# A change to a kernel

A Trainium2 kernel in raw Bass for eight cores. Each change is traced through the code before it is run; then its result is given, and at the end why.

## The inputs

From the reference program:

~~~python
kernel_name = 'mk_seq_postln_d1_jaxref_1024_a9e519'
def setup_inputs(seed: int = 0):
    np.random.seed(seed)
    _w = jnp.asarray
    def _L0_attn_setup():
        import jax, jax.numpy as jnp
        import numpy as np
        key = jax.random.key(seed)
        kx, kf = jax.random.split(key)
        x = jax.random.normal(kx, (4, 8192, 1024), dtype=jnp.float32)
        filt = jax.random.normal(kf, (2048,), dtype=jnp.float32)
        return {'x': x, 'filt': filt}
    _L0_attn_in = _L0_attn_setup()
    def _L0_ffn_setup():
        import jax, jax.numpy as jnp
        import numpy as np
        TOP_K = 2
        NUM_EXPERTS = 8
        B, T, H, F = (4, 2048, 1024, 4096)
        key = jax.random.key(seed)
        ks = jax.random.split(key, 6)
        s_in = 1.0 / np.sqrt(H)
        s_ff = 1.0 / np.sqrt(F)
        return {'x': jax.random.normal(ks[0], (B, T, H), dtype=jnp.float32), 'router_w': jax.random.normal(ks[1], (NUM_EXPERTS, H), dtype=jnp.float32) * s_in, 'router_b': jax.random.normal(ks[2], (NUM_EXPERTS,), dtype=jnp.float32) * 0.01, 'gate_w': jax.random.normal(ks[3], (NUM_EXPERTS, F, H), dtype=jnp.float32) * s_in, 'up_w': jax.random.normal(ks[4], (NUM_EXPERTS, F, H), dtype=jnp.float32) * s_in, 'down_w': jax.random.normal(ks[5], (NUM_EXPERTS, H, F), dtype=jnp.float32) * s_ff}
    _L0_ffn_in = _L0_ffn_setup()
    _d = {
        "L0_attn_x": _L0_attn_in["x"],
        "L0_attn_filt": _L0_attn_in["filt"],
        "L0_ffn_router_w": _L0_ffn_in["router_w"],
        "L0_ffn_router_b": _L0_ffn_in["router_b"],
        "L0_ffn_gate_w": _L0_ffn_in["gate_w"],
        "L0_ffn_up_w": _L0_ffn_in["up_w"],
        "L0_ffn_down_w": _L0_ffn_in["down_w"],
    }
    _x0 = _d["L0_attn_x"]
    _d["L0_attn_x"] = jax.random.normal(jax.random.fold_in(jax.random.key(seed), 1), (16, 2048, 1024), dtype=_x0.dtype)
    del _x0
    return _d
~~~

## The kernel

This version passes the check below. Parts that the changes do not touch are left out, as marked.

~~~python
import numpy as np
import ml_dtypes
import concourse.bass as bass
import concourse.mybir as mybir
from concourse.ap import AP
from concourse.bass_utils import run_bass_kernel_spmd
from contextlib import ExitStack
F32 = mybir.dt.float32
BF16 = mybir.dt.bfloat16
I32 = mybir.dt.int32
AF = mybir.ActivationFunctionType
ALU = mybir.AluOpType
AX = mybir.AxisListType
D = 1024
T = 2048
BPC = 2
TOK = BPC * T
NKT = T // 128
NLT = BPC * NKT
NE = 8
FF = 4096
DC = D // 128
EPS = 1e-5
NT = 71
GT = 12
NG = 6
NTG = [12, 12, 12, 12, 12, 11]
NWL = 4
KS = 4
NFO = 8
NPH = 3 * NFO
RING = 3
SLOTB = 8192
NXS = 6
REG = TOK
NRT = 8
NRB = NLT // NRT
NX32 = 6
NYS = 24
TBW = 2 * NRB + 3 + 36 + 2 * KS + 3
TBE = TBW + 7
CW8, CE4, CKK, CEI, CJ, CGM, CJP, CPH = 0, 8, 16, 48, 56, 128, 200, 272
NCONST = 296
ORDER = [(0, NKT - 1 - i) for i in range(8)] \
    + [(b, (7 if b == 0 else NKT - 1) - i) for i in range(8) for b in range(BPC)] \
    + [(1, 7 - i) for i in range(8)]
def tok_tile(l):
    return ORDER[l][0] * NKT + ORDER[l][1]
def t_use_h(g, fo, j):
    if g == 0 and fo == 0:
        return j + min(2 * j + 5, GT)
    return GT + sum(96 + NTG[i + 1] for i in range(g)) + 12 * fo + j
def t_use_x(g, t):
    return t + max(0, (t - 3) // 2) if g == 0 else t_use_h(g - 1, NFO - 1, 11) + 1 + t
def gu_before(g, fo, v):
    return sum(2 * NFO * NTG[i] for i in range(g)) + 2 * NTG[g] * fo + v
def pair_last(g, j):
    return (j // 6) * NTG[g] + min(2 * (j % 6) + 1, NTG[g] - 1)
def phase_at(pn, k):
    g, ph = divmod(pn, NPH)
    fo, c = divmod(ph, 3)
    if c == 2:
        return True, gu_before(g, fo, 2 * NTG[g] * k // NWL)
    return False, gu_before(g, fo, c * NTG[g] + NTG[g] * k // NWL)
def phase_end(pn):
    g, ph = divmod(pn, NPH)
    fo, c = divmod(ph, 3)
    if c == 2:
        return True, gu_before(g, fo, 2 * NTG[g])
    return False, gu_before(g, fo, (c + 1) * NTG[g])
def build_nc():
    nc = bass.Bass("TRN2", target_bir_lowering=False)
    x_in = nc.dram_tensor("x", [TOK, D], F32, kind="ExternalInput")
    mt_in = nc.dram_tensor("mt", [128, T], F32, kind="ExternalInput")
    idn_in = nc.dram_tensor("idn", [128, 128], BF16, kind="ExternalInput")
    ones_in = nc.dram_tensor("ones", [128, 128], BF16, kind="ExternalInput")
    tri_in = nc.dram_tensor("tri", [128, 128], BF16, kind="ExternalInput")
    cst_in = nc.dram_tensor("cst", [128, NCONST], F32, kind="ExternalInput")
    rwt_in = nc.dram_tensor("rwt", [128, DC * NE], F32, kind="ExternalInput")
    rbb_in = nc.dram_tensor("rbb", [128, NE], F32, kind="ExternalInput")
    wall = nc.dram_tensor("wall", [NE * NPH * 128, 4096], F32, kind="ExternalInput")
    yout = nc.dram_tensor("yout", [TOK, D], F32, kind="ExternalOutput")
    y1d = nc.dram_tensor("y1d", [TOK, D], F32, kind="Internal")
    xs = nc.dram_tensor("xs", [NE * REG, D // 2], I32, kind="Internal")
    ys = nc.dram_tensor("ys", [NT * 128, D], F32, kind="Internal")
    TE, VE, SC, GP, SY = nc.tensor, nc.vector, nc.scalar, nc.gpsimd, nc.sync
    with ExitStack() as st:
        def sem(name):
            return st.enter_context(nc.semaphore(name))
        def sb(stack, name, cols, dt):
            return stack.enter_context(nc.sbuf_tensor(name, [128, cols], dt))
# ... lines 92 to 120 left out
        tb = sem("tb")
        xg_ld = [sem(f"xg_ld{s}") for s in range(NXS)]
        w_ld = [sem(f"w_ld{s}") for s in range(RING)]
        stg_set = sem("stg_set")
# ... lines 125 to 127 left out
        t_mm = sem("t_mm")
        t_ev = sem("t_ev")
        dn_mm = sem("dn_mm")
        acc_done = sem("acc_done")
        ys_st = sem("ys_st")
        ga_ld = [sem(f"ga_ld{s}") for s in range(3)]
        gb_ld = [sem(f"gb_ld{s}") for s in range(3)]
        yr_ld = [sem(f"yr_ld{s}") for s in range(3)]
        f1_done = sem("f1_done")
        f2_done = sem("f2_done")
        st2_done = sem("st2_done")
        mv2_done = sem("mv2_done")
        sd2_done = sem("sd2_done")
        rs2_done = sem("rs2_done")
        o_done = sem("o_done")
        y_out = [sem(f"y_out{s}") for s in range(3)]
        p0 = st.enter_context(nc.psum_tensor("p0", [128, 512], F32))
        p1 = st.enter_context(nc.psum_tensor("p1", [128, 512], F32))
        p2 = st.enter_context(nc.psum_tensor("p2", [128, 512], F32))
        pt = [st.enter_context(nc.psum_tensor(f"pt{i}", [128, 1024], BF16)) for i in range(2)]
        p5 = st.enter_context(nc.psum_tensor("p5", [128, 512], F32))
        p6 = st.enter_context(nc.psum_tensor("p6", [128, 512], F32))
        p7 = st.enter_context(nc.psum_tensor("p7", [128, 512], F32))
        mixb = [p0, p1, p2]
        lgb = [p5, p6]
        gub = [p0, p1, p2]
        dnb = [p5, p6, p7]
        idn = sb(st, "idn_sb", 128, BF16)
        cst = sb(st, "cst_sb", NCONST, F32)
        epsc = sb(st, "epsc", 1, F32)
        g1 = sb(st, "g1", NLT, F32)
        g2 = sb(st, "g2", NLT, F32)
        ps1 = sb(st, "ps1", NLT, I32)
        ps2 = sb(st, "ps2", NLT, I32)
        xidx = sb(st, "xidx", 72, I32)
        sltb = sb(st, "sltb", 72, I32)
        widx = sb(st, "widx", NG * KS * NPH, I32)
        ring = sb(st, "ring", RING * KS * SLOTB // 2, BF16)
        stg = [sb(st, f"stg{s}", D, BF16) for s in range(NXS)]
        xs_rows = GP.alloc_register("xs_rows")
        w_rows = GP.alloc_register("w_rows")
        ys_rows = GP.alloc_register("ys_rows")
        GP.reg_mov(xs_rows, NE * REG - 1)
        GP.reg_mov(w_rows, NE * NPH * 128 - 1)
        GP.reg_mov(ys_rows, NT * 128 - 1)
        def cc(off, n):
            return cst[:, off:off + n]
        with ExitStack() as sm:
            mt = sb(sm, "mt_sb", T, BF16)
            ones = sb(sm, "ones_sb", 128, BF16)
            tri = sb(sm, "tri_sb", 128, BF16)
            rw32 = sb(sm, "rw32", DC * NE, F32)
# ... lines 180 to 200 left out
            oh1 = sb(sm, "oh1", NLT * NE, F32)
            oh2 = sb(sm, "oh2", NLT * NE, F32)
# ... lines 203 to 206 left out
            pos1 = sb(sm, "pos1", NLT, F32)
            pos2 = sb(sm, "pos2", NLT, F32)
# ... lines 209 to 235 left out
            ez = sb(sm, "ez", NG * KS, F32)
            off8 = sb(sm, "off8", NE, F32)
            tk2 = sb(sm, "tk2", NLT * NE, F32)
            add1 = sb(sm, "add1", NLT, F32)
            add2 = sb(sm, "add2", NLT, F32)
            def xbf(b, kb, c0=0, n=D):
                return ring[:, (b * NKT + kb) * D + c0:(b * NKT + kb) * D + c0 + n]
            def yhi(l, c0=0, n=D):
                k = l % NYS
                if k < NKT:
                    return ring[:, (BPC * NKT + k) * D + c0:(BPC * NKT + k) * D + c0 + n]
                return yhx[k - NKT][:, c0:c0 + n]
            def v8(buf, n=NRT):
                return buf.rearrange("p (t e) -> p t e", e=NE)
            def col(ap):
                return ap.rearrange("p (t o) -> p t o", o=1)
            def over_t(ap, n):
                return ap.rearrange("p (o e) -> p o e", o=1).broadcast_to([128, n, NE])
            def over_e(ap, n):
                return col(ap).broadcast_to([128, n, NE])
            def a_sync():
                def x32_load(l):
                    SY.dma_start(
                        out=x32[l % NX32][:, :],
                        in_=AP(x_in, tok_tile(l) * 128 * D, [[D, 128], [1, D]])
                    ).then_inc(x32_in[l % NX32], 16)
                x32_load(0)
                x32_load(1)
                x32_load(2)
                SY.dma_start(out=idn[:, :], in_=idn_in.ap()).then_inc(const_in, 16)
                SY.dma_start(out=ones[:, :], in_=ones_in.ap()).then_inc(const_in, 16)
                SY.dma_start(out=tri[:, :], in_=tri_in.ap()).then_inc(const_in, 16)
                SY.dma_start(out=cst[:, :], in_=cst_in.ap()).then_inc(const_in, 16)
                SY.dma_start(out=rw32[:, :], in_=rwt_in.ap()).then_inc(const_in, 16)
                SY.dma_start(out=rb[:, :], in_=rbb_in.ap()).then_inc(const_in, 16)
                for l in range(3, NX32):
                    x32_load(l)
                for l in range(NLT):
                    if l + NX32 < NLT:
                        SY.wait_ge(r1_add, 2 * l + 2)
                        SY.wait_ge(xbf_done, l + 1)
                        x32_load(l + NX32)
                    SY.wait_ge(y1_done, l + 1)
                    SY.dma_start(
                        out=AP(y1d, tok_tile(l) * 128 * D, [[D, 128], [1, D]]),
                        in_=y1w[l % 4][:, :]).then_inc(y1_st[l % 4], 16)
                for s in range(4):
                    SY.wait_ge(y1_st[s], 16 * NLT // 4)
            def a_gpsimd():
                GP.dma_start(out=mt[:, :], in_=mt_in.ap()).then_inc(mt_ld, 16)
                for s in range(NXS):
                    GP.memset(stg[s][:, :], 0.0).then_inc(stg_set)
                def scatter(q):
                    GP.wait_ge(pos_done, q + 1)
                    GP.wait_ge(yhi_done, NRT * q + NRT)
                    for l in range(NRT * q, NRT * q + NRT):
                        if l + NRT + 6 < NLT:
                            GP.wait_ge(y1_done, l + NRT + 6)
                        GP.indirect_dma_start(
                            out=xs.ap(),
                            out_offset=bass.IndirectOffsetOnAxis(
                                ap=pos1i[:, l:l + 1], axis=0),
                            in_=yhi(l).bitcast(I32), in_offset=None,
                            bounds_check=xs_rows, oob_is_err=False
                        ).then_inc(xs_st[q], 16)
                        GP.indirect_dma_start(
                            out=xs.ap(),
                            out_offset=bass.IndirectOffsetOnAxis(
                                ap=pos2i[:, l:l + 1], axis=0),
                            in_=yhi(l).bitcast(I32), in_offset=None,
                            bounds_check=xs_rows, oob_is_err=False
                        ).then_inc(xs_st[q], 16)
                for q in range(NRB):
                    scatter(q)
# ... lines 310 to 389 left out
                def cast(l):
                    b, k = ORDER[l]
                    SC.wait_ge(x32_in[l % NX32], 16 * (l // NX32 + 1))
                    SC.activation(xbf(b, k), x32[l % NX32][:, :],
                                  AF.Copy).then_inc(xbf_done)
# ... lines 395 to 422 left out
            def a_vector():
                VE.memset(macc[:, 0:NE], 0.0).then_inc(macc_done)
                VE.memset(epsc[:, :], EPS).then_inc(eps_set)
                def split():
                    VE.wait_ge(const_in, 16 * 6)
                    rx = rwx[:, :].rearrange("p (c e) -> p c e", e=2 * NE)
                    VE.tensor_copy(out=rx[:, :, 0:NE], in_=v8(rw32[:, :])).then_inc(rw_split)
                    VE.wait_ge(rw_split, 1)
                    VE.tensor_tensor(out=rx[:, :, NE:2 * NE], in0=v8(rw32[:, :]),
                                     in1=rx[:, :, 0:NE], op=ALU.subtract).then_inc(rw_split)
                def norm_stats(l):
                    S, Y = l % 2, l % 4
# ... lines 435 to 452 left out
                def norm_apply(l):
                    S, Y = l % 2, l % 4
                    VE.wait_ge(sd1_done, l + 1)
                    VE.reciprocal(out=rsd[S][:, :], in_=sdv[S][:, :]).then_inc(rs1_done)
                    VE.wait_ge(rs1_done, l + 1)
                    VE.tensor_scalar(out=y1w[Y][:, :], in0=y1w[Y][:, :],
                                     scalar1=mv[S][:, 0:1], scalar2=rsd[S][:, :],
                                     op0=ALU.subtract, op1=ALU.mult).then_inc(y1_done)
                def low(l):
                    VE.wait_ge(y1_done, l + 1)
                    VE.wait_ge(yhi_done, l + 1)
                    if l >= 2:
                        VE.wait_ge(yt_mm, 2 * (l - 2) + 2)
                    VE.tensor_tensor(out=ylo[l % 2][:, :], in0=y1w[l % 4][:, :], in1=yhi(l),
                                     op=ALU.subtract).then_inc(ylo_done)
                RT = 16
# ... lines 469 to 564 left out
            def tables():
# ... lines 566 to 622 left out
                VE.tensor_tensor(out=ten[:, :], in0=ten[:, :], in1=lst[:, :],
                                 op=ALU.add).then_inc(tb)
                jb = col(cc(CJ, 72)).broadcast_to([128, 72, NE])
                VE.tensor_tensor(out=v8(sa[:, :]), in0=jb, in1=over_t(tbs[:, :], 72),
# ... lines 627 to 639 left out
                VE.wait_ge(tb, b + 23)
                VE.reduce_sum(out=col(exj[:, 1:73]), in_=v8(tm[:, :]), axis=AX.X).then_inc(tb)
                VE.reduce_sum(out=col(kbj[:, :]), in_=v8(sa[:, :]), axis=AX.X).then_inc(tb)
                VE.wait_ge(tb, b + 25)
                VE.tensor_tensor(out=v8(tm[:, :]), in0=v8(sel[:, :]), in1=over_t(cnt[:, :], 72),
# ... lines 645 to 647 left out
                VE.scalar_tensor_tensor(out=rkj[:, :], in0=kbj[:, :], scalar=-128.0,
                                        in1=cc(CJP, 72), op0=ALU.mult,
                                        op1=ALU.add).then_inc(tb)
                VE.wait_ge(tb, b + 28)
                VE.reduce_sum(out=col(cj[:, :]), in_=v8(tm[:, :]), axis=AX.X).then_inc(tb)
                VE.tensor_tensor(out=nq[:, :], in0=nq[:, :], in1=cc(CGM, 72),
                                 op=ALU.mult).then_inc(tb)
                VE.wait_ge(tb, b + 30)
                VE.tensor_tensor_scan(out=sl[:, :], data0=cc(CGM, 72), data1=nq[:, :],
                                      initial=0.0, op0=ALU.mult, op1=ALU.add).then_inc(tb)
                VE.tensor_tensor(out=oob[:, :], in0=rkj[:, :], in1=cj[:, :],
                                 op=ALU.is_ge).then_inc(tb)
                VE.wait_ge(tb, b + 32)
                VE.scalar_tensor_tensor(out=rkj[:, :], in0=exj[:, 1:73], scalar=float(REG),
                                        in1=rkj[:, :], op0=ALU.mult, op1=ALU.add).then_inc(tb)
                VE.tensor_scalar(out=sltb[:, :], in0=sl[:, :], scalar1=float(SLOTB), scalar2=None,
                                 op0=ALU.mult).then_inc(tb)
                VE.tensor_scalar(out=exj[:, 1:73], in0=exj[:, 1:73], scalar1=1.0, scalar2=None,
                                 op0=ALU.add).then_inc(tb)
                VE.wait_ge(tb, b + 35)
                VE.scalar_tensor_tensor(out=xidx[:, :], in0=oob[:, :], scalar=100000.0,
                                        in1=rkj[:, :], op0=ALU.mult, op1=ALU.add).then_inc(tb)
                n = b + 36
                esv = es[:, :].rearrange("p (g k) -> p g k", k=KS)
                for k in range(KS):
# ... lines 673 to 677 left out
                    VE.reduce_max(out=esv[:, :, k:k + 1],
                                  in_=esx[:, :].rearrange("p (g j) -> p g j", j=GT),
                                  axis=AX.X).then_inc(tb)
                    n += 2
                VE.wait_ge(tb, n)
# ... lines 683 to 685 left out
                VE.scalar_tensor_tensor(out=eb[:, :], in0=es[:, :], scalar=float(NPH * 128),
                                        in1=ez[:, :], op0=ALU.mult, op1=ALU.add).then_inc(tb)
                VE.wait_ge(tb, n + 2)
                VE.tensor_tensor(
# ... lines 690 to 692 left out
                    in1=cc(CPH, NPH).rearrange("p (o h) -> p o h", o=1)
                        .broadcast_to([128, NG * KS, NPH]), op=ALU.add).then_inc(tb)
                VE.scalar_tensor_tensor(out=off8[:, :], in0=tbs[:, :], scalar=128.0,
                                        in1=cc(CE4, NE), op0=ALU.mult,
                                        op1=ALU.subtract).then_inc(tb)
                VE.wait_ge(tb, n + 4)
                for oh, ad, pf, pi in ((oh1, add1, pos1, ps1), (oh2, add2, pos2, ps2)):
                    VE.wait_ge(tb, n + 4)
                    VE.tensor_tensor(out=v8(tk2[:, :]), in0=v8(oh[:, :]),
                                     in1=over_t(off8[:, :], NLT), op=ALU.mult).then_inc(tb)
                    VE.wait_ge(tb, n + 5)
                    VE.reduce_sum(out=col(ad[:, :]), in_=v8(tk2[:, :]), axis=AX.X).then_inc(tb)
                    VE.wait_ge(tb, n + 6)
                    VE.tensor_tensor(out=pi[:, :], in0=pf[:, :], in1=ad[:, :],
                                     op=ALU.add).then_inc(tb)
                    n += 3
            a_sync()
            a_gpsimd()
            a_tensor()
            a_scalar()
            a_vector()
        with ExitStack() as sf:
            xT = sb(sf, "xT", DC * GT * 128, BF16)
            hT = sb(sf, "hT", 4 * GT * 128, BF16)
            acc = [sb(sf, f"acc{t}", D, F32) for t in range(GT)]
            sil = [sb(sf, f"sil{s}", 256, F32) for s in range(4)]
            hs = [sb(sf, f"hs{s}", 512, BF16) for s in range(3)]
            ring_at = nc.lookup_mloc(ring).addr
            xTv = xT[:, :].rearrange("p (c k) -> p c k", k=GT * 128)
            hTv = hT[:, :].rearrange("p (c k) -> p c k", k=GT * 128)
            def b_gpsimd():
                def x_gather(g, t):
                    n = g * GT + t
                    if n >= NXS:
                        gp, tp = divmod(n - NXS, GT)
                        GP.wait_ge(t_mm, t_use_x(gp, tp) + 1)
                    GP.indirect_dma_start(
                        out=stg[n % NXS][:, :].bitcast(I32), out_offset=None, in_=xs.ap(),
                        in_offset=bass.IndirectOffsetOnAxis(ap=xidx[:, n:n + 1], axis=0),
                        bounds_check=xs_rows, oob_is_err=False
                    ).then_inc(xg_ld[n % NXS], 16)
                def w_load(pn, k):
                    g, ph = divmod(pn, NPH)
                    if pn >= RING:
                        down, n = phase_end(pn - RING)
                        if k == 0 and down:
                            GP.wait_ge(dn_mm, n)
                        elif k == 0:
                            GP.wait_ge(gu_mm, n)
                        else:
                            down, n = phase_at(pn - RING + 1, k)
                            GP.wait_ge(dn_mm if down else gu_mm, n)
                    i = (g * KS + k) * NPH + ph
                    at = (pn % RING) * KS * 4096 + k * 4096
                    GP.indirect_dma_start(
                        out=ring[:, at:at + 4096],
                        out_offset=None, in_=wall.ap(),
                        in_offset=bass.IndirectOffsetOnAxis(ap=widx[:, i:i + 1], axis=0),
                        bounds_check=w_rows, oob_is_err=False
                    ).then_inc(w_ld[pn % RING], 16)
                GP.wait_ge(tb, TBW)
                GP.wait_ge(mix_mm, 2 * NLT)
                for k in range(NWL):
                    w_load(0, k)
                GP.wait_ge(stg_set, NXS)
                for q in range(NRB):
                    GP.wait_ge(xs_st[q], 2 * NRT * 16)
                for t in range(NXS):
                    x_gather(0, t)
                GP.wait_ge(mix_mm, 2 * NLT)
                for k in range(NWL):
                    w_load(1, k)
                for t in range(NXS, GT):
                    x_gather(0, t)
                for g in range(NG):
                    for ph in range(NPH):
                        pn = g * NPH + ph
                        for k in range(NWL if pn > 1 else 0):
                            w_load(pn, k)
                            if g > 0 and ph == 1:
                                for t in range(NXS, NTG[g]):
                                    if 2 * (t - NXS) * NWL // 24 == k:
                                        x_gather(g, t)
                        if g + 1 < NG and ph == 6:
                            for t in range(NXS):
                                x_gather(g + 1, t)
            def b_sync():
                for g in range(NG):
                    for t in range(NTG[g]):
                        SY.wait_ge(acc_done, gu_before(g, NFO - 1, 2 * t + 2))
                        SY.dma_start(
                            out=AP(ys, (g * GT + t) * 128 * D, [[D, 128], [1, D]]),
                            in_=acc[t][:, :]).then_inc(ys_st, 16)
                SY.wait_ge(ys_st, 16 * NT)
            def b_tensor():
                slot = [[TE.alloc_register(f"slot{p}_{t}") for t in range(GT)] for p in range(2)]
# ... lines 789 to 793 left out
                def w_ap(i):
                    return ring[:, bass.ds((wrow[i] - ring_at) // 2, 512)]
                def x_transposes(g, t):
                    n = g * GT + t
                    k = t_use_x(g, t)
                    TE.wait_ge(xg_ld[n % NXS], 16 * (n // NXS + 1))
                    if k >= 2:
                        TE.wait_ge(t_ev, k - 1)
                    for dc in range(DC):
                        tr = TE.transpose(pt[k % 2][:, dc * 128:(dc + 1) * 128],
                                          stg[n % NXS][:, dc * 128:(dc + 1) * 128], idn[:, :])
                    tr.then_inc(t_mm)
                def h_transposes(g, fo, j):
                    c, i = divmod(j, 6)
                    k = t_use_h(g, fo, j)
                    hp = (g * NFO + fo) * 12 + j
                    n = min(2, NTG[g] - 2 * i)
                    TE.wait_ge(hm_done, gu_before(g, fo, pair_last(g, j) + 1))
                    TE.wait_ge(t_ev, k - 1)
                    for s in range(2):
                        for u in range(n):
                            tr = TE.transpose(
                                pt[k % 2][:, s * 256 + u * 128:s * 256 + (u + 1) * 128],
                                hs[hp % 3][:, u * 256 + s * 128:u * 256 + (s + 1) * 128],
                                idn[:, :])
                    tr.then_inc(t_mm)
                def gate_up(g, fo, v):
                    c, t = divmod(v, NTG[g])
# ... lines 822 to 824 left out
                    if t == 0:
                        TE.wait_ge(w_ld[pn % RING], 64 * (pn // RING + 1))
                    if fo == 0 and c == 0:
                        TE.wait_ge(t_ev, t_use_x(g, t) + 1)
                    if n >= 3:
                        TE.wait_ge(hm_done, n - 2)
# ... lines 831 to 837 left out
                def down(g, fo, w):
# ... lines 839 to 842 left out
                    if w == 0:
                        TE.wait_ge(w_ld[pn % RING], 64 * (pn // RING + 1))
                    TE.wait_ge(t_ev, t_use_h(g, fo, 6 + t // 2) + 1)
                    if m >= 3:
# ... lines 847 to 853 left out
                    mm.then_inc(dn_mm)
                TE.wait_ge(tb, TBW)
                for t in range(GT):
                    TE.reg_load(slot[0][t], sltb[0:1, t:t + 1])
# ... lines 858 to 880 left out
            def b_scalar():
                def x_evict(g, t):
                    k = t_use_x(g, t)
                    SC.wait_ge(t_mm, k + 1)
                    SC.activation(xTv[:, :, t * 128:(t + 1) * 128],
                                  pt[k % 2][:, :].rearrange("p (c k) -> p c k", k=128),
                                  AF.Copy).then_inc(t_ev)
                def h_evict(g, fo, j):
                    c, i = divmod(j, 6)
                    k = t_use_h(g, fo, j)
                    n = min(2, NTG[g] - 2 * i)
                    SC.wait_ge(t_mm, k + 1)
                    SC.activation(
                        hTv[:, 2 * c:2 * c + 2, i * 256:i * 256 + n * 128],
                        pt[k % 2][:, 0:512].rearrange("p (s k) -> p s k", k=256)[:, :, 0:n * 128],
                        AF.Copy).then_inc(t_ev)
                for s in range(4):
                    SC.wait_ge(y1_st[s], 16 * NLT // 4)
                SC.wait_ge(tb, TBE)
                x_evict(0, 0)
                x_evict(0, 1)
# ... lines 902 to 923 left out
                            for t in range(NTG[g + 1]):
                                x_evict(g + 1, t)
            def b_vector():
                for g in range(NG):
                    nt = NTG[g]
                    for fo in range(NFO):
                        for v in range(2 * nt):
                            n = gu_before(g, fo, v)
                            c, t = divmod(v, nt)
                            j = c * 6 + t // 2
                            hp = (g * NFO + fo) * 12 + j
                            VE.wait_ge(sil_done, n + 1)
                            if hp >= 3:
                                gp, rem = divmod(hp - 3, NFO * 12)
                                VE.wait_ge(t_mm, t_use_h(gp, rem // 12, rem % 12) + 1)
                            VE.tensor_tensor(out=hs[hp % 3][:, (t % 2) * 256:(t % 2 + 1) * 256],
                                             in0=sil[n % 4][:, :], in1=gub[n % 3][:, 256:512],
                                             op=ALU.mult).then_inc(hm_done)
                        for w in range(2 * nt):
                            t, dh = divmod(w, 2)
                            m = gu_before(g, fo, w)
                            av = acc[t][:, dh * 512:(dh + 1) * 512]
                            VE.wait_ge(dn_mm, m + 1)
                            if fo == 0:
                                if g > 0:
                                    VE.wait_ge(ys_st, 16 * g * GT)
                                VE.tensor_copy(out=av, in_=dnb[m % 3][:, :]).then_inc(acc_done)
                            else:
                                VE.wait_ge(acc_done, gu_before(g, fo - 1, w) + 1)
                                VE.tensor_tensor(out=av, in0=dnb[m % 3][:, :], in1=av,
                                                 op=ALU.add).then_inc(acc_done)
            b_gpsimd()
            b_sync()
# ... lines 957 to 960 left out
        with ExitStack() as sz:
# ... lines 962 to 966 left out
            mv2 = [sb(sz, f"mv2_{s}", 2, F32) for s in range(2)]
            sd2 = [sb(sz, f"sd2_{s}", 1, F32) for s in range(2)]
            rs2 = [sb(sz, f"rs2_{s}", 1, F32) for s in range(2)]
            def c_gpsimd():
                for l in range(NLT):
                    S = l % 3
                    if l >= 3:
                        GP.wait_ge(f1_done, l - 2)
                    GP.indirect_dma_start(
                        out=ga[S][:, :], out_offset=None, in_=ys.ap(),
                        in_offset=bass.IndirectOffsetOnAxis(ap=ps1[:, l:l + 1], axis=0),
                        bounds_check=ys_rows, oob_is_err=False).then_inc(ga_ld[S], 16)
                    if l >= 3:
                        GP.wait_ge(f2_done, l - 2)
                    GP.indirect_dma_start(
                        out=gb[S][:, :], out_offset=None, in_=ys.ap(),
                        in_offset=bass.IndirectOffsetOnAxis(ap=ps2[:, l:l + 1], axis=0),
                        bounds_check=ys_rows, oob_is_err=False).then_inc(gb_ld[S], 16)
            def c_sync():
                for l in range(NLT + 3):
                    if l < NLT:
                        if l >= 3:
                            SY.wait_ge(o_done, l - 2)
                        SY.dma_start(
                            out=yr[l % 3][:, :],
                            in_=AP(y1d, tok_tile(l) * 128 * D, [[D, 128], [1, D]])
                        ).then_inc(yr_ld[l % 3], 16)
                    if l >= 3:
                        k = l - 3
                        SY.wait_ge(o_done, k + 1)
                        SY.dma_start(
                            out=AP(yout, tok_tile(k) * 128 * D, [[D, 128], [1, D]]),
                            in_=ob[k % 3][:, :]).then_inc(y_out[k % 3], 16)
                for s in range(3):
                    SY.wait_ge(y_out[s], 16 * ((NLT - s + 2) // 3))
            def c_scalar():
                for l in range(NLT):
                    SC.wait_ge(mv2_done, l + 1)
                    if l >= 2:
                        SC.wait_ge(rs2_done, l - 1)
                    SC.activation(sd2[l % 2][:, :], mv2[l % 2][:, 1:2], AF.Sqrt,
                                  bias=epsc[:, :]).then_inc(sd2_done)
            def c_vector():
                def combine(l):
                    S, H = l % 3, l % 2
                    VE.wait_ge(ga_ld[S], 16 * (l // 3 + 1))
                    VE.wait_ge(yr_ld[S], 16 * (l // 3 + 1))
                    VE.scalar_tensor_tensor(out=yr[S][:, :], in0=ga[S][:, :],
                                            scalar=g1[:, l:l + 1], in1=yr[S][:, :],
                                            op0=ALU.mult, op1=ALU.add).then_inc(f1_done)
                    VE.wait_ge(gb_ld[S], 16 * (l // 3 + 1))
                    VE.wait_ge(f1_done, l + 1)
                    VE.scalar_tensor_tensor(out=yr[S][:, :], in0=gb[S][:, :],
                                            scalar=g2[:, l:l + 1], in1=yr[S][:, :],
                                            op0=ALU.mult, op1=ALU.add).then_inc(f2_done)
                    VE.wait_ge(f2_done, l + 1)
                    VE.bn_stats(st2[H][:, 0:6], yr[S][:, 0:512]).then_inc(st2_done)
                    VE.bn_stats(st2[H][:, 6:12], yr[S][:, 512:1024]).then_inc(st2_done)
                    VE.wait_ge(st2_done, 2 * l + 2)
                    VE.bn_aggr(mv2[H][:, :], st2[H][:, :]).then_inc(mv2_done)
                def norm(l):
                    S, H = l % 3, l % 2
                    VE.wait_ge(sd2_done, l + 1)
                    VE.reciprocal(out=rs2[H][:, :], in_=sd2[H][:, :]).then_inc(rs2_done)
                    VE.wait_ge(rs2_done, l + 1)
                    if l >= 3:
                        VE.wait_ge(y_out[S], 16 * (l // 3))
                    VE.tensor_scalar(out=ob[S][:, :], in0=yr[S][:, :],
                                     scalar1=mv2[H][:, 0:1], scalar2=rs2[H][:, :],
                                     op0=ALU.subtract, op1=ALU.mult).then_inc(o_done)
                for l in range(NLT):
                    combine(l)
                    if l >= 1:
                        norm(l - 1)
                norm(NLT - 1)
# ... lines 1042 to 1058 left out
    idn = np.eye(128, dtype=np.float32).astype(ml_dtypes.bfloat16)
# ... lines 1060 to 1063 left out
    cst = np.zeros((128, NCONST), dtype=np.float32)
# ... lines 1065 to 1103 left out
~~~

## The check

Each version is built for the chip and then run in the instruction-level simulator with its race detector on. The run must end, and the outputs must be finite and agree with the reference within bounds. A version can fail by a data race, a semaphore race, a deadlock, NaN or inf, wrong values, a read of memory that it has not written, or a refusal by the build. The simulator fills memory that was never written with NaN and refuses most reads of bytes that still belong to an earlier tile.

## Change 1, to the kernel above

~~~diff
--- before.py
+++ after.py
@@ -35,10 +35,12 @@
 REG = TOK
 NRT = 8
 NRB = NLT // NRT
+LATE = (NG - 1) * GT * 128
+NEB = 5
 NX32 = 6
 NYS = 24
 TBW = 2 * NRB + 3 + 36 + 2 * KS + 3
-TBE = TBW + 7
+TBE = TBW + 17
 CW8, CE4, CKK, CEI, CJ, CGM, CJP, CPH = 0, 8, 16, 48, 56, 128, 200, 272
 NCONST = 296
 ORDER = [(0, NKT - 1 - i) for i in range(8)] \
@@ -68,6 +70,16 @@
     if c == 2:
         return True, gu_before(g, fo, 2 * NTG[g])
     return False, gu_before(g, fo, (c + 1) * NTG[g])
+def early_at(fo, v):
+    for i in range(4):
+        a = (4 + 5 * i, 6 + 5 * i) if fo == 0 else (1 + 6 * i, 3 + 6 * i)
+        if v in a:
+            return 4 * fo + i, a.index(v)
+    return None
+EARLY_LD = {(0, 0, 0): 0, (0, 0, 2): 1, (0, 0, 3): 2, (0, 1, 1): 3}
+EARLY_LD.update({(fo, c, k): 4 * fo + i for fo in range(1, NFO)
+                 for i, (c, k) in ((1, (0, 1)), (2, (0, 3)), (3, (1, 1)))})
+EARLY_LD.update({(fo - 1, 1, 3): 4 * fo for fo in range(1, NFO)})
 def build_nc():
     nc = bass.Bass("TRN2", target_bir_lowering=False)
     x_in = nc.dram_tensor("x", [TOK, D], F32, kind="ExternalInput")
@@ -130,6 +142,13 @@
         dn_mm = sem("dn_mm")
         acc_done = sem("acc_done")
         ys_st = sem("ys_st")
+        ey_ld = [sem(f"ey_ld{s}") for s in range(2)]
+        ea_ld = [sem(f"ea_ld{s}") for s in range(2)]
+        eb_ld = [sem(f"eb_ld{s}") for s in range(2)]
+        e1_done = sem("e1_done")
+        e2_done = sem("e2_done")
+        ez_st = [sem(f"ez_st{s}") for s in range(2)]
+        gab_set = sem("gab_set")
         ga_ld = [sem(f"ga_ld{s}") for s in range(3)]
         gb_ld = [sem(f"gb_ld{s}") for s in range(3)]
         yr_ld = [sem(f"yr_ld{s}") for s in range(3)]
@@ -139,6 +158,7 @@
         mv2_done = sem("mv2_done")
         sd2_done = sem("sd2_done")
         rs2_done = sem("rs2_done")
+        nm2_done = sem("nm2_done")
         o_done = sem("o_done")
         y_out = [sem(f"y_out{s}") for s in range(3)]
         p0 = st.enter_context(nc.psum_tensor("p0", [128, 512], F32))
@@ -153,26 +173,35 @@
         gub = [p0, p1, p2]
         dnb = [p5, p6, p7]
         idn = sb(st, "idn_sb", 128, BF16)
-        cst = sb(st, "cst_sb", NCONST, F32)
         epsc = sb(st, "epsc", 1, F32)
         g1 = sb(st, "g1", NLT, F32)
         g2 = sb(st, "g2", NLT, F32)
+        g1e = sb(st, "g1e", NLT, F32)
+        g2e = sb(st, "g2e", NLT, F32)
+        g1l = sb(st, "g1l", NLT, F32)
+        g2l = sb(st, "g2l", NLT, F32)
+        ps1l = sb(st, "ps1l", NLT, I32)
+        ps2l = sb(st, "ps2l", NLT, I32)
         ps1 = sb(st, "ps1", NLT, I32)
         ps2 = sb(st, "ps2", NLT, I32)
         xidx = sb(st, "xidx", 72, I32)
         sltb = sb(st, "sltb", 72, I32)
         widx = sb(st, "widx", NG * KS * NPH, I32)
         ring = sb(st, "ring", RING * KS * SLOTB // 2, BF16)
-        stg = [sb(st, f"stg{s}", D, BF16) for s in range(NXS)]
+        stga = sb(st, "stg", NXS * D, BF16)
+        stg = [stga[:, s * D:(s + 1) * D] for s in range(NXS)]
         xs_rows = GP.alloc_register("xs_rows")
         w_rows = GP.alloc_register("w_rows")
         ys_rows = GP.alloc_register("ys_rows")
+        ys_early = GP.alloc_register("ys_early")
         GP.reg_mov(xs_rows, NE * REG - 1)
         GP.reg_mov(w_rows, NE * NPH * 128 - 1)
         GP.reg_mov(ys_rows, NT * 128 - 1)
+        GP.reg_mov(ys_early, LATE - 1)
         def cc(off, n):
             return cst[:, off:off + n]
         with ExitStack() as sm:
+            cst = sb(sm, "cst_sb", NCONST, F32)
             mt = sb(sm, "mt_sb", T, BF16)
             ones = sb(sm, "ones_sb", 128, BF16)
             tri = sb(sm, "tri_sb", 128, BF16)
@@ -236,6 +265,7 @@
             ez = sb(sm, "ez", NG * KS, F32)
             off8 = sb(sm, "off8", NE, F32)
             tk2 = sb(sm, "tk2", NLT * NE, F32)
+            ismain = sb(sm, "ismain", NLT, F32)
             add1 = sb(sm, "add1", NLT, F32)
             add2 = sb(sm, "add2", NLT, F32)
             def xbf(b, kb, c0=0, n=D):
@@ -284,7 +314,7 @@
             def a_gpsimd():
                 GP.dma_start(out=mt[:, :], in_=mt_in.ap()).then_inc(mt_ld, 16)
                 for s in range(NXS):
-                    GP.memset(stg[s][:, :], 0.0).then_inc(stg_set)
+                    GP.memset(stg[s], 0.0).then_inc(stg_set)
                 def scatter(q):
                     GP.wait_ge(pos_done, q + 1)
                     GP.wait_ge(yhi_done, NRT * q + NRT)
@@ -696,16 +726,31 @@
                                         in1=cc(CE4, NE), op0=ALU.mult,
                                         op1=ALU.subtract).then_inc(tb)
                 VE.wait_ge(tb, n + 4)
-                for oh, ad, pf, pi in ((oh1, add1, pos1, ps1), (oh2, add2, pos2, ps2)):
+                for oh, ad, pf, pi, gg, ge, gl, pl in (
+                        (oh1, add1, pos1, ps1, g1, g1e, g1l, ps1l),
+                        (oh2, add2, pos2, ps2, g2, g2e, g2l, ps2l)):
                     VE.wait_ge(tb, n + 4)
                     VE.tensor_tensor(out=v8(tk2[:, :]), in0=v8(oh[:, :]),
                                      in1=over_t(off8[:, :], NLT), op=ALU.mult).then_inc(tb)
                     VE.wait_ge(tb, n + 5)
                     VE.reduce_sum(out=col(ad[:, :]), in_=v8(tk2[:, :]), axis=AX.X).then_inc(tb)
                     VE.wait_ge(tb, n + 6)
-                    VE.tensor_tensor(out=pi[:, :], in0=pf[:, :], in1=ad[:, :],
+                    VE.tensor_tensor(out=ad[:, :], in0=pf[:, :], in1=ad[:, :],
                                      op=ALU.add).then_inc(tb)
-                    n += 3
+                    VE.wait_ge(tb, n + 7)
+                    VE.tensor_copy(out=pi[:, :], in_=ad[:, :]).then_inc(tb)
+                    VE.tensor_scalar(out=ismain[:, :], in0=ad[:, :], scalar1=float(LATE),
+                                     scalar2=None, op0=ALU.is_lt).then_inc(tb)
+                    VE.wait_ge(tb, n + 9)
+                    VE.tensor_tensor(out=ge[:, :], in0=gg[:, :], in1=ismain[:, :],
+                                     op=ALU.mult).then_inc(tb)
+                    VE.scalar_tensor_tensor(out=pl[:, :], in0=ismain[:, :], scalar=1e6,
+                                            in1=ad[:, :], op0=ALU.mult,
+                                            op1=ALU.add).then_inc(tb)
+                    VE.wait_ge(tb, n + 10)
+                    VE.tensor_tensor(out=gl[:, :], in0=gg[:, :], in1=ge[:, :],
+                                     op=ALU.subtract).then_inc(tb)
+                    n += 8
             a_sync()
             a_gpsimd()
             a_tensor()
@@ -717,17 +762,39 @@
             acc = [sb(sf, f"acc{t}", D, F32) for t in range(GT)]
             sil = [sb(sf, f"sil{s}", 256, F32) for s in range(4)]
             hs = [sb(sf, f"hs{s}", 512, BF16) for s in range(3)]
+            eb3 = sb(sf, "eb3", D, F32)
             ring_at = nc.lookup_mloc(ring).addr
             xTv = xT[:, :].rearrange("p (c k) -> p c k", k=GT * 128)
             hTv = hT[:, :].rearrange("p (c k) -> p c k", k=GT * 128)
+            def ebuf(n):
+                k = n % NEB
+                if k < 3:
+                    return stga[:, k * 2 * D:(k + 1) * 2 * D].bitcast(F32)
+                return eb3[:, :] if k == 3 else acc[GT - 1][:, :]
             def b_gpsimd():
+                def early_gathers(l):
+                    if l == 0:
+                        GP.wait_ge(t_mm, t_use_x(NG - 1, NTG[NG - 1] - 1) + 1)
+                        GP.wait_ge(ys_st, 16 * GT * (NG - 1))
+                    if l >= 2:
+                        GP.wait_ge(ez_st[l % 2], 16 * (l // 2))
+                    GP.indirect_dma_start(
+                        out=ebuf(3 * l + 1), out_offset=None, in_=AP(ys, 0, [[D, LATE], [1, D]]),
+                        in_offset=bass.IndirectOffsetOnAxis(ap=ps1[:, l:l + 1], axis=0),
+                        bounds_check=ys_early, oob_is_err=False).then_inc(ea_ld[l % 2], 16)
+                    if l >= 1:
+                        GP.wait_ge(e1_done, l)
+                    GP.indirect_dma_start(
+                        out=ebuf(3 * l + 2), out_offset=None, in_=AP(ys, 0, [[D, LATE], [1, D]]),
+                        in_offset=bass.IndirectOffsetOnAxis(ap=ps2[:, l:l + 1], axis=0),
+                        bounds_check=ys_early, oob_is_err=False).then_inc(eb_ld[l % 2], 16)
                 def x_gather(g, t):
                     n = g * GT + t
                     if n >= NXS:
                         gp, tp = divmod(n - NXS, GT)
                         GP.wait_ge(t_mm, t_use_x(gp, tp) + 1)
                     GP.indirect_dma_start(
-                        out=stg[n % NXS][:, :].bitcast(I32), out_offset=None, in_=xs.ap(),
+                        out=stg[n % NXS].bitcast(I32), out_offset=None, in_=xs.ap(),
                         in_offset=bass.IndirectOffsetOnAxis(ap=xidx[:, n:n + 1], axis=0),
                         bounds_check=xs_rows, oob_is_err=False
                     ).then_inc(xg_ld[n % NXS], 16)
@@ -769,6 +836,11 @@
                         pn = g * NPH + ph
                         for k in range(NWL if pn > 1 else 0):
                             w_load(pn, k)
+                            if pn >= (NG - 1) * NPH + 2:
+                                run = pn - 2 - (NG - 1) * NPH
+                                at = (run // 3, run % 3, k)
+                                if at in EARLY_LD:
+                                    early_gathers(EARLY_LD[at])
                             if g > 0 and ph == 1:
                                 for t in range(NXS, NTG[g]):
                                     if 2 * (t - NXS) * NWL // 24 == k:
@@ -776,8 +848,30 @@
                         if g + 1 < NG and ph == 6:
                             for t in range(NXS):
                                 x_gather(g + 1, t)
+                early_gathers(NLT - 1)
             def b_sync():
+                def early_row(l):
+                    if l == 0:
+                        SY.wait_ge(t_mm, t_use_x(NG - 1, NTG[NG - 1] - 1) + 1)
+                    if l >= 2:
+                        SY.wait_ge(e2_done, l - 1)
+                    SY.dma_start(
+                        out=ebuf(3 * l),
+                        in_=AP(y1d, tok_tile(l) * 128 * D, [[D, 128], [1, D]])
+                    ).then_inc(ey_ld[l % 2], 16)
+                def early_store(l):
+                    SY.wait_ge(e2_done, l + 1)
+                    SY.dma_start(
+                        out=AP(y1d, tok_tile(l) * 128 * D, [[D, 128], [1, D]]),
+                        in_=ebuf(3 * l + 2)).then_inc(ez_st[l % 2], 16)
                 for g in range(NG):
+                    if g == NG - 1:
+                        early_row(0)
+                        early_row(1)
+                        for l in range(NLT):
+                            early_store(l)
+                            if l + 2 < NLT:
+                                early_row(l + 2)
                     for t in range(NTG[g]):
                         SY.wait_ge(acc_done, gu_before(g, NFO - 1, 2 * t + 2))
                         SY.dma_start(
@@ -801,7 +895,8 @@
                         TE.wait_ge(t_ev, k - 1)
                     for dc in range(DC):
                         tr = TE.transpose(pt[k % 2][:, dc * 128:(dc + 1) * 128],
-                                          stg[n % NXS][:, dc * 128:(dc + 1) * 128], idn[:, :])
+                                          stga[:, n % NXS * D + dc * 128:
+                                               n % NXS * D + (dc + 1) * 128], idn[:, :])
                     tr.then_inc(t_mm)
                 def h_transposes(g, fo, j):
                     c, i = divmod(j, 6)
@@ -924,6 +1019,19 @@
                             for t in range(NTG[g + 1]):
                                 x_evict(g + 1, t)
             def b_vector():
+                def early_sum(l, step):
+                    if step == 0:
+                        VE.wait_ge(ey_ld[l % 2], 16 * (l // 2 + 1))
+                        VE.wait_ge(ea_ld[l % 2], 16 * (l // 2 + 1))
+                        VE.scalar_tensor_tensor(
+                            out=ebuf(3 * l + 1), in0=ebuf(3 * l + 1), scalar=g1e[:, l:l + 1],
+                            in1=ebuf(3 * l), op0=ALU.mult, op1=ALU.add).then_inc(e1_done)
+                    else:
+                        VE.wait_ge(eb_ld[l % 2], 16 * (l // 2 + 1))
+                        VE.wait_ge(e1_done, l + 1)
+                        VE.scalar_tensor_tensor(
+                            out=ebuf(3 * l + 2), in0=ebuf(3 * l + 2), scalar=g2e[:, l:l + 1],
+                            in1=ebuf(3 * l + 1), op0=ALU.mult, op1=ALU.add).then_inc(e2_done)
                 for g in range(NG):
                     nt = NTG[g]
                     for fo in range(NFO):
@@ -939,6 +1047,8 @@
                             VE.tensor_tensor(out=hs[hp % 3][:, (t % 2) * 256:(t % 2 + 1) * 256],
                                              in0=sil[n % 4][:, :], in1=gub[n % 3][:, 256:512],
                                              op=ALU.mult).then_inc(hm_done)
+                            if g == NG - 1 and early_at(fo, v):
+                                early_sum(*early_at(fo, v))
                         for w in range(2 * nt):
                             t, dh = divmod(w, 2)
                             m = gu_before(g, fo, w)
@@ -967,22 +1077,26 @@
             mv2 = [sb(sz, f"mv2_{s}", 2, F32) for s in range(2)]
             sd2 = [sb(sz, f"sd2_{s}", 1, F32) for s in range(2)]
             rs2 = [sb(sz, f"rs2_{s}", 1, F32) for s in range(2)]
+            nm2 = [sb(sz, f"nm2_{s}", 1, F32) for s in range(2)]
             def c_gpsimd():
+                GP.wait_ge(gab_set, 6)
                 for l in range(NLT):
                     S = l % 3
                     if l >= 3:
                         GP.wait_ge(f1_done, l - 2)
                     GP.indirect_dma_start(
                         out=ga[S][:, :], out_offset=None, in_=ys.ap(),
-                        in_offset=bass.IndirectOffsetOnAxis(ap=ps1[:, l:l + 1], axis=0),
+                        in_offset=bass.IndirectOffsetOnAxis(ap=ps1l[:, l:l + 1], axis=0),
                         bounds_check=ys_rows, oob_is_err=False).then_inc(ga_ld[S], 16)
                     if l >= 3:
                         GP.wait_ge(f2_done, l - 2)
                     GP.indirect_dma_start(
                         out=gb[S][:, :], out_offset=None, in_=ys.ap(),
-                        in_offset=bass.IndirectOffsetOnAxis(ap=ps2[:, l:l + 1], axis=0),
+                        in_offset=bass.IndirectOffsetOnAxis(ap=ps2l[:, l:l + 1], axis=0),
                         bounds_check=ys_rows, oob_is_err=False).then_inc(gb_ld[S], 16)
             def c_sync():
+                for s in range(2):
+                    SY.wait_ge(ez_st[s], 16 * NLT // 2)
                 for l in range(NLT + 3):
                     if l < NLT:
                         if l >= 3:
@@ -1000,24 +1114,36 @@
                 for s in range(3):
                     SY.wait_ge(y_out[s], 16 * ((NLT - s + 2) // 3))
             def c_scalar():
-                for l in range(NLT):
+                def root(l):
                     SC.wait_ge(mv2_done, l + 1)
                     if l >= 2:
                         SC.wait_ge(rs2_done, l - 1)
                     SC.activation(sd2[l % 2][:, :], mv2[l % 2][:, 1:2], AF.Sqrt,
                                   bias=epsc[:, :]).then_inc(sd2_done)
+                def apply(l):
+                    S, H = l % 3, l % 2
+                    SC.wait_ge(nm2_done, l + 1)
+                    if l >= 3:
+                        SC.wait_ge(y_out[S], 16 * (l // 3))
+                    SC.activation(ob[S][:, :], yr[S][:, :], AF.Identity, bias=nm2[H][:, :],
+                                  scale=rs2[H][:, :]).then_inc(o_done)
+                for l in range(NLT):
+                    root(l)
+                    if l >= 1:
+                        apply(l - 1)
+                apply(NLT - 1)
             def c_vector():
                 def combine(l):
                     S, H = l % 3, l % 2
                     VE.wait_ge(ga_ld[S], 16 * (l // 3 + 1))
                     VE.wait_ge(yr_ld[S], 16 * (l // 3 + 1))
                     VE.scalar_tensor_tensor(out=yr[S][:, :], in0=ga[S][:, :],
-                                            scalar=g1[:, l:l + 1], in1=yr[S][:, :],
+                                            scalar=g1l[:, l:l + 1], in1=yr[S][:, :],
                                             op0=ALU.mult, op1=ALU.add).then_inc(f1_done)
                     VE.wait_ge(gb_ld[S], 16 * (l // 3 + 1))
                     VE.wait_ge(f1_done, l + 1)
                     VE.scalar_tensor_tensor(out=yr[S][:, :], in0=gb[S][:, :],
-                                            scalar=g2[:, l:l + 1], in1=yr[S][:, :],
+                                            scalar=g2l[:, l:l + 1], in1=yr[S][:, :],
                                             op0=ALU.mult, op1=ALU.add).then_inc(f2_done)
                     VE.wait_ge(f2_done, l + 1)
                     VE.bn_stats(st2[H][:, 0:6], yr[S][:, 0:512]).then_inc(st2_done)
@@ -1027,13 +1153,16 @@
                 def norm(l):
                     S, H = l % 3, l % 2
                     VE.wait_ge(sd2_done, l + 1)
+                    if l >= 2:
+                        VE.wait_ge(o_done, l - 1)
                     VE.reciprocal(out=rs2[H][:, :], in_=sd2[H][:, :]).then_inc(rs2_done)
                     VE.wait_ge(rs2_done, l + 1)
-                    if l >= 3:
-                        VE.wait_ge(y_out[S], 16 * (l // 3))
-                    VE.tensor_scalar(out=ob[S][:, :], in0=yr[S][:, :],
-                                     scalar1=mv2[H][:, 0:1], scalar2=rs2[H][:, :],
-                                     op0=ALU.subtract, op1=ALU.mult).then_inc(o_done)
+                    VE.scalar_tensor_tensor(out=nm2[H][:, :], in0=mv2[H][:, 0:1], scalar=-1.0,
+                                            in1=rs2[H][:, :], op0=ALU.mult,
+                                            op1=ALU.mult).then_inc(nm2_done)
+                for s in range(3):
+                    VE.memset(ga[s][:, :], 0.0).then_inc(gab_set)
+                    VE.memset(gb[s][:, :], 0.0).then_inc(gab_set)
                 for l in range(NLT):
                     combine(l)
                     if l >= 1:
~~~

### Trace

**1. Diff, hunk by hunk.**
- Constants: LATE=60·128=7680, NEB=5, TBE=TBW+17. `early_at` and `EARLY_LD` schedule 32 tiles across group 5.
- New semaphores: ey_ld, ea_ld, eb_ld, ez_st (two each), e1_done, e2_done, gab_set, nm2_done.
- SBUF: cst moves into `sm`. New are g1e, g2e, g1l, g2l, ps1l, ps2l, ismain, eb3 and nm2. The six stg tiles become slices of stga.
- tables: eight increments of tb per pass instead of three.
- Phase B: GP gathers, SY rows and stores, and VE sums over five rotating ebufs.
- Phase C: late indices and weights, memsets of ga/gb, and the final normalisation moves from VE to SC.

**2. Do the tb counts still agree?** off8 makes n+4, where TBW=n+3. One pass adds tk2 (n+5), reduce (n+6), add (n+7), copy and ismain (n+9), ge (n+10), pl (n+11), gl (n+12). That is eight, so `n += 8` is right, and TBE=TBW+1+16. The wait n+9 precedes both uses of ismain; n+10 follows ge before gl. The second pass waits for the full count before reusing tk2 and ismain. Values are integers below 2^24 (1e6 plus under 9088), so the I32 outputs are exact. The writers of g1 and g2 are in left-out lines of the vector code.

**3. Space.** Persistent bytes per partition: idn 256, epsc padded 32, g1/g2/ps1/ps2 512, the six new arrays 768, xidx and sltb 576, widx 2304, ring 98304, stga 12288; sum 115040. Phase B: xT 24576, hT 12288, acc 49152, sil 4096, hs 3072, eb3 4096; sum 97280. Total 212320. The Trainium skill gives about 208 KiB usable after the descriptor scratch, so about 500 bytes remain. Leaving cst persistent (1184) would have overflowed. The `sm` peak grows 896 bytes (−416 persistent, +1312); its total cannot be formed because lines are left out. cst is read in printed lines only by phase A code.

**4. Is each ebuf free before it is overwritten?** Tile l uses 3l (row), 3l+1 (first gather and sum) and 3l+2 (second gather and sum), modulo 5.
- 3l+1 last held 3(l−2)+2, the source of store l−2. `GP.wait_ge(ez_st[l % 2], 16 * (l // 2))` covers it: l=2 waits 16, l=31 waits 240, i.e. store 29.
- 3l+2 last held row l−1, read by sum 1 of l−1; `e1_done, l` covers it.
- 3l last held 3(l−2)+1, read by sum 2 of l−2; `e2_done, l - 1` covers it.

First use: l=0 takes stga thirds 0, 1, 2, after t_mm for x transpose (5,10). Tile 1 takes eb3, acc[11] and third 0. acc[11] is last used by group 4, whose stores are complete at ys_st ≥ 960; group 5 has only t=0..10. GP holds that wait, and row 3, which later lands in acc[11], waits e2_done ≥ 2. Closed.

**5. Can any shared semaphore mix two DMAs?** ey_ld[0] for row 2 is issued only after e2_done ≥ 1, so row 0 has been consumed. Gather 2 waits for store 0, hence both gathers of tile 0 were consumed. Store 2 follows sum 2 of tile 2, which needs gather 2 and so store 0 completed. Each wait is for a full multiple of 16. No mixing.

**6. Does the schedule deadlock?** The gather after `w_load(pn,k)` has run=pn−122, so it waits for the PE to reach phase run at k/4.
- l=0: after phase 119's downs and group 4's stores; VE needs it at v=4.
- l=1: gu count 5; needed at v=9. Its second half waits e1_done ≥ 1 (v=4).
- l=2: gu 8, store 0 (v=6), e1_done 2 (v=9); needed at v=14.
- l=3: gu 13, store 1 (v=11), e1_done 3 (v=14); needed at v=19.
- l=4: gu 19, store 2 (v=16), e1_done 4 (v=19); needed at fo=1, v=1.
- Middle, l=5: fo=1 gu 2, store 3 (fo 0, v=21), e1_done 5 (v=1); needed at v=7.
- Last: pn=143 gives run 21=(7,0), so (7,1,1) never fires; `early_gathers(NLT - 1)` after the loop issues tile 31. It waits e1_done 31 (fo 7, v=13) and store 29 (v=9); needed at v=19.

When GP blocks, phases run and run+1 are already loaded, and the VE step it awaits lies in those phases or earlier. `if n >= 3: TE.wait_ge(hm_done, n - 2)` leaves PE room ahead of VE. SY goes row 0, row 1, store 0, row 2, store 1; each row from row 2 on waits only on an earlier sum. Group 5's ys stores come after, and no group 5 sum needs them. The PE's exact interleave is left out. No cycle in the printed waits.

**7. Skipped gather rows: can stale bytes be NaN?** Index ≥ 7680 leaves the buffer untouched and g1e is 0 there. stga holds bf16 data from the memset or gathers; a bf16 pair read as fp32 takes its exponent from a finite bf16, so it is finite. acc[11] holds group 4 sums; eb3 first holds row 1. Zero times finite adds nothing. In phase C, ga and gb are memset and `GP.wait_ge(gab_set, 6)` precedes the gathers. g1l is g1 or 0, so the two sums split each contribution exactly once.

**8. DRAM order.** Early gathers name ys rows 0..7679 only; group 5 stores write later rows. y1d rows are read, then rewritten after e2_done; c_sync waits ez_st to 256 on both (16 stores each) before reloading. Store 31 reads stga, which outlives the scopes; store 29 was the last from acc[11] and was awaited by tile 31. The lines between phases B and C are left out; nothing printed shows the new memsets meeting a live reader, as VE has by then waited on every dn_mm.

**9. Phase C hand-over.** SC computes yr·rs2 + nm2 with nm2=−mean·rs2, the same normalisation. rs2 and nm2 slots are rewritten at l after `o_done, l - 1`, i.e. apply(l−2). yr reload l waits o_done ≥ l−2, now SC's read of l−3. ob reuse waits `y_out[S], 16 * (l // 3)`. SC order root 0, root 1, apply 0 meets VE's combine 0, combine 1, norm 0; row 3 needs apply 0, which root 1 does not hold. mv2 is visible to VE through sd2_done. Legal and live.

**10. Weighing.** No fault follows from the printed lines. The riskiest access is the gather into a rotating ebuf, closed by the ez_st and e1_done waits. The residual doubt is SBUF space in phase A and the margin of about 500 bytes in phase B. The forecast is a pass.

Verdict before the run: it passes the check (chance of passing: 87 in 100).

### Result

The version passed the check. It also gave the right result on a Trainium2 chip.

## Why change 1 passed

A near version failed with a semaphore race:

~~~text
SemaphoreRace: Pool (I-4695) waits for semaphore $167 ez_st >= 16, which can be met by SP (I-5107) (incremented it to 16) and also by SP (I-5111) (incremented it to 32): on hardware the wait may pass after either.
~~~

From that version to this one:

~~~diff
--- before.py
+++ after.py
@@ -148,5 +148,5 @@
         e1_done = sem("e1_done")
         e2_done = sem("e2_done")
-        ez_st = sem("ez_st")
+        ez_st = [sem(f"ez_st{s}") for s in range(2)]
         gab_set = sem("gab_set")
         ga_ld = [sem(f"ga_ld{s}") for s in range(3)]
@@ -778,7 +778,7 @@
                         GP.wait_ge(ys_st, 16 * GT * (NG - 1))
                     if l >= 2:
-                        GP.wait_ge(ez_st, 16 * (l - 1))
+                        GP.wait_ge(ez_st[l % 2], 16 * (l // 2))
                     GP.indirect_dma_start(
-                        out=ebuf(3 * l + 1), out_offset=None, in_=ys.ap(),
+                        out=ebuf(3 * l + 1), out_offset=None, in_=AP(ys, 0, [[D, LATE], [1, D]]),
                         in_offset=bass.IndirectOffsetOnAxis(ap=ps1[:, l:l + 1], axis=0),
                         bounds_check=ys_early, oob_is_err=False).then_inc(ea_ld[l % 2], 16)
@@ -786,5 +786,5 @@
                         GP.wait_ge(e1_done, l)
                     GP.indirect_dma_start(
-                        out=ebuf(3 * l + 2), out_offset=None, in_=ys.ap(),
+                        out=ebuf(3 * l + 2), out_offset=None, in_=AP(ys, 0, [[D, LATE], [1, D]]),
                         in_offset=bass.IndirectOffsetOnAxis(ap=ps2[:, l:l + 1], axis=0),
                         bounds_check=ys_early, oob_is_err=False).then_inc(eb_ld[l % 2], 16)
@@ -864,5 +864,5 @@
                     SY.dma_start(
                         out=AP(y1d, tok_tile(l) * 128 * D, [[D, 128], [1, D]]),
-                        in_=ebuf(3 * l + 2)).then_inc(ez_st, 16)
+                        in_=ebuf(3 * l + 2)).then_inc(ez_st[l % 2], 16)
                 for g in range(NG):
                     if g == NG - 1:
@@ -1096,5 +1096,6 @@
                         bounds_check=ys_rows, oob_is_err=False).then_inc(gb_ld[S], 16)
             def c_sync():
-                SY.wait_ge(ez_st, 16 * NLT)
+                for s in range(2):
+                    SY.wait_ge(ez_st[s], 16 * NLT // 2)
                 for l in range(NLT + 3):
                     if l < NLT:
~~~

The easiest break is the reuse of an `ebuf` slot. Tile 2's first gather writes `ebuf(7)`, which is `ebuf(2)`, the source of store 0. `GP.wait_ge(ez_st[l % 2], 16 * (l // 2))` protects it, together with `.then_inc(ez_st[l % 2], 16)` in the store.

The near version had one semaphore and `GP.wait_ge(ez_st, 16 * (l - 1))`. Its message has Pool waiting for 16 while two SP increments, to 16 and to 32, can both meet the wait. These are stores 0 and 1: only `early_store` raises `ez_st`, SP issues its stores in order, and in the near version the Pool wait for 16 is tile 2's. Store 1 needs only tile 1's sums, whose gathers precede this Pool wait, so nothing holds it back until the wait has passed or until store 0 has raised the semaphore.

With two semaphores, only store 0 can bring `ez_st[0]` to 16. Store 2 needs `e2_done` 3, hence tile 2's gathers, hence that wait passed.

The deciding rule is in the message. The Trainium skill's DMA page gives the chip side: when two DMAs in flight share a semaphore, the later one's engine completions can fill the count before the earlier has landed. The near version's effect on a chip: not run. The final waits, 256 on each, cover 16 stores each.

The same diff also narrows the source of both gathers to `LATE` rows; what that alone prevents is not run.

The trace in hindsight. The forecast was right. Step 5 decided it: store 2 "needs gather 2 and so store 0 completed", which is what the single semaphore lacked. Step 4 closed the slot reuse. The 212320 bytes, `TBW + 17`, 960, 240 and 256 all recount, as do the trips of step 6.

Steps 2, 3, 6 and 8 left something to unprinted lines: the writers of `g1` and `g2`, the phase A space total, the PE interleave, and the code between the last two phases. The passing build and run settle the space doubt and show that this version ends without a reported race; the chip run gave the right result too.

To carry over. When a change makes a consumer wait on a count that several DMA stores raise, check whether the next store on that semaphore can be issued before the wait passes and before the increments it counts have landed; with two in flight, as here, one semaphore per alternating store keeps each count unique, provided the store after next depends on that wait or on the increments it counts.
